# A change to a kernel

A Trainium2 kernel in Tile for eight cores. Each change is traced through the code before it is run; then its result is given, and at the end why.

## The inputs

From the reference program:

~~~python
kernel_name = 'mk_prb_d1_jaxref_r4_87a0d9'
~~~

The reference program's inputs, by name, type and shape, before any split over the cores:

~~~text
L0_attn_x: bfloat16 [2, 2048, 256]
L0_attn_Wq: bfloat16 [256, 256]
L0_attn_bq: bfloat16 [256]
L0_attn_Wk: bfloat16 [256, 256]
L0_attn_bk: bfloat16 [256]
L0_attn_Wv: bfloat16 [256, 256]
L0_attn_bv: bfloat16 [256]
L0_attn_Wo: bfloat16 [256, 256]
L0_attn_bo: bfloat16 [256]
L0_attn_relative_k: bfloat16 [511, 16]
L0_attn_relative_v: bfloat16 [511, 16]
L0_ffn_router_w: bfloat16 [8, 256]
L0_ffn_gate_w: bfloat16 [8, 256, 512]
L0_ffn_gate_b: bfloat16 [8, 512]
L0_ffn_up_w: bfloat16 [8, 256, 512]
L0_ffn_up_b: bfloat16 [8, 512]
L0_ffn_down_w: bfloat16 [8, 512, 256]
L0_ffn_down_b: bfloat16 [8, 256]
~~~

## The kernel

This version passes the check below. Parts that the changes do not touch are left out, as marked.

~~~python
import numpy as np
import concourse.bass as bass
from concourse import mybir
BF = mybir.dt.bfloat16
F32 = mybir.dt.float32
I32 = mybir.dt.int32
ALU = mybir.AluOpType
ACT = mybir.ActivationFunctionType
AX = mybir.AxisListType
ENG = mybir.EngineType
NB = 16
NCH = 8
UMIN = -796
TW = 1308
WMIN = -831
A1W = 768
NW1 = 448
NW2 = 708
EXT = 1535
SUM_LO, SUM_HI = 1e-25, 1e25
def input_shard_spec():
    return {"L0_attn_x": ("core_a", None, None)}
def band_kind(c, rb):
    lo, hi = 256 * c, 256 * c + 255
    if rb * 128 - hi > 255:
        return 1
    if rb * 128 + 127 - lo < -766:
        return -1
    return 0
def consts():
    parts = []
    parts.append(np.eye(128))
# ... lines 33 to 35 left out
    parts.append(bc)
# ... lines 37 to 39 left out
    parts.append(s.reshape(128, 64))
# ... lines 41 to 46 left out
    mk = np.zeros((128, 3, 2))
    for q in range(128):
        k, h2 = q % 32, (q // 32) % 2
        for kind in range(3):
            if k < 16 or (kind == 0 and k == 16) or (kind == 2 and k == 18):
                mk[q, kind, h2] = 1.0
    parts.append(mk.reshape(128, 6))
# ... lines 54 to 58 left out
    parts.append(m32)
# ... lines 60 to 62 left out
    parts.append(m8)
    parts.append(np.ones((128, 1)))
    er = np.zeros((128, 2, 4))
    for a in range(2):
        for j in range(4):
            er[32 * j + 16 + 2 * a, a, j] = 1.0
    parts.append(er.reshape(128, 8))
    return np.concatenate(parts, axis=1).astype(np.float32)
def kernel(tc, ins, outs):
    nc = tc.nc
    out = outs[0]
    x = ins["L0_attn_x"]
    q64 = (nc.sync.partition_id() % 4) * 64
    relk = ins["L0_attn_relative_k"]
    relv = ins["L0_attn_relative_v"]
    CT = nc.inline_tensor(consts(), name="consts_tab")
    per_cm = tc.sbuf_pool(name="per", bufs=1)
    per = per_cm.__enter__()
    work_cm = tc.sbuf_pool(name="work", bufs=2)
    work = work_cm.__enter__()
    dram_cm = tc.tile_pool(name="dram", bufs=1, space=bass.MemoryType.DRAM)
# ... lines 84 to 89 stand in the diff
    ps_s = ps_s_cm.__enter__()
    ps_v_cm = tc.psum_pool(name="ps_v", bufs=1)
    ps_v = ps_v_cm.__enter__()
    ps_m_cm = tc.psum_pool(name="ps_m", bufs=1)
    ps_m = ps_m_cm.__enter__()
    xo = per.tile([128, 4, 256], BF, name="xo")
    for ch in range(2):
        src = x[0].rearrange("(t c r) d -> c r t d", t=4, c=2, r=256)[ch]
        nc.sync.dma_start(out=xo[64 * ch:64 * ch + 64], in_=src[bass.ds(q64, 64)])
    cf = per.tile([128, 353], F32, name="cf")
    nc.scalar.dma_start(out=cf[:], in_=CT[:, :])
    wsb = {}
    for nme in ("Wq", "Wk", "Wv", "Wo"):
        wsb[nme] = pro.tile([128, 2, 256], BF, name="w_" + nme)
    xb = pro.tile([128, NB, 256], BF, name="xb")
    def load_w(nme):
# ... lines 106 to 115 left out
    for a, t in ((0, 0), (1, 510)):
        nc.scalar.dma_start(out=rel8[:, a], in_=relk[t:t + 1].to_broadcast([8, 16]))
# ... lines 118 to 126 left out
    gub = pro.tile([32, 2, 128], BF, name="gub")
    nc.sync.dma_start(out=gub[:, 0], in_=ins["L0_ffn_gate_b"].rearrange("e (f p) -> (e f) p", p=128))
    nc.sync.dma_start(out=gub[:, 1], in_=ins["L0_ffn_up_b"].rearrange("e (f p) -> (e f) p", p=128))
    rk_sb = pro.tile([128, 4, 16], BF, name="rk_sb")
    nc.sync.dma_start(out=rk_sb[:, 0:3], in_=relk[0:384].rearrange("(t p) k -> p t k", p=128))
    nc.sync.dma_start(out=rk_sb[0:127, 3], in_=relk[384:511])
    bv3 = pro.tile([128, 256], BF, name="bv3")
    nc.sync.dma_start(out=bv3[:], in_=ins["L0_attn_bv"][:].unsqueeze(0).to_broadcast([128, 256]))
    rv2 = pro.tile([128, 2, 16], BF, name="rv2")
    for a, t in ((0, 0), (1, 510)):
        nc.sync.dma_start(out=rv2[:, a], in_=relv[t:t + 1].to_broadcast([128, 16]))
    experts = {}
    def load_expert(e):
        gw = wpool.tile([128, 2, 512], BF, name="gw")
        uw = wpool.tile([128, 2, 512], BF, name="uw")
        dw = wpool.tile([128, 4, 256], BF, name="dw")
        nc.sync.dma_start(out=gw[:], in_=ins["L0_ffn_gate_w"][e].rearrange("(k p) f -> p k f", p=128))
        nc.sync.dma_start(out=uw[:], in_=ins["L0_ffn_up_w"][e].rearrange("(k p) f -> p k f", p=128))
        nc.sync.dma_start(out=dw[:], in_=ins["L0_ffn_down_w"][e].rearrange("(k p) f -> p k f", p=128))
        experts[e] = (gw, uw, dw)
    load_expert(0)
    ext_v = dram.tile([EXT, 16], BF, name="ext_v")
    nc.sync.dma_start(out=ext_v[0:257], in_=relv[0:1].to_broadcast([257, 16]))
# ... lines 150 to 155 stand in the diff
    nc.sync.dma_start(out=dbo[0:8], in_=ins["L0_ffn_down_b"][:, :])
    nc.sync.dma_start(out=dbo[8:9], in_=ins["L0_attn_bo"][:].unsqueeze(0))
    rw = pro.tile([8, 256], BF, name="rw")
    nc.sync.dma_start(out=rw[:], in_=ins["L0_ffn_router_w"][:, :])
    cb = per.tile([128, 353], BF, name="cb")
    nc.vector.tensor_copy(cb[:], cf[:])
    identf = cf[:, 0:128]
    ident = cb[:, 0:128]
    bcb = cb[:, 128:256]
    ssel = cb[:, 256:320].rearrange("p (j m) -> p j m", j=2)
    mr = cb[:, 320:324]
    mq = cb[:, 324:328]
    mkf = cf[:, 328:334].rearrange("p (k h) -> p k h", k=3)
    m32 = cf[:, 334:336]
    m8 = cf[:, 336:344]
    onesf = cf[:, 344:345]
    E = per.tile([128, 8, 128], BF, name="E")
    nc.gpsimd.tensor_copy(E[:], cf[:, 345:353].unsqueeze(2).to_broadcast([128, 8, 128]))
    eps = per.tile([128, 1], F32, name="eps")
    nc.vector.memset(eps[:], -0.5)
    def ln_stats(src, n):
        mv = pro.tile([128, n, 2], F32, name="mv%d" % n, bufs=3)
        for j in range(n):
            st = pro.tile([128, 6], F32, name="bnst", bufs=4)
            nc.vector.bn_stats(st[:], src[:, j])
            nc.vector.bn_aggr(mv[:, j], st[:])
        ve = pro.tile([128, n], F32, name="ve%d" % n, bufs=3)
        nc.vector.tensor_scalar_add(ve[:], mv[:, :, 1], 1e-5)
        rs = pro.tile([128, n], F32, name="rs%d" % n, bufs=3)
        nc.gpsimd.tensor_tensor(rs[:], ve[:], eps[:].to_broadcast([128, n]), op=ALU.pow)
        nm = pro.tile([128, n], F32, name="nm%d" % n, bufs=3)
        nc.vector.scalar_tensor_tensor(nm[:], mv[:, :, 0], -1.0, rs[:], ALU.mult, ALU.mult)
        return mv, rs, nm
    rot = [0]
    def misc(shape, dt=F32):
        return ps_m.tile(shape, dt, name="m")
    def psum(shape, dt=F32):
        rot[0] += 1
        k = rot[0] % 4
        return misc(shape, dt) if k == 3 else ps_v.tile(shape, dt, name=("av", "ar0", "ar1")[k])
    mvo, rso, nmo = ln_stats(xo, 4)
    xn_o = pro.tile([128, 4, 256], BF, name="xn_o")
    for t in range(4):
        nc.vector.tensor_scalar(xn_o[:, t], xo[:, t], mvo[:, t, 0:1], rso[:, t:t + 1], ALU.subtract, ALU.mult)
    xnT = per.tile([128, 2, 512], BF, name="xnT")
    pt = psum([128, 2, 512], BF)
    for kt in range(2):
        for t in range(4):
            nc.tensor.transpose(pt[:, kt, 128 * t:128 * t + 128], xn_o[:, t, 128 * kt:128 * kt + 128], ident)
    nc.scalar.copy(xnT[:], pt[:])
    def wT(nme):
        pt = psum([128, 2, 256], BF)
        for o in range(2):
            for kt in range(2):
                nc.tensor.transpose(pt[:, kt, 128 * o:128 * o + 128], wsb[nme][:, o, 128 * kt:128 * kt + 128], ident)
        return pt
    rp = pro.tile([2, 8, 16], BF, name="rp")
    nc.vector.tensor_copy(rp[:], rel2[:].unsqueeze(1).to_broadcast([2, 8, 16]))
# ... lines 214 to 216 left out
    nc.vector.tensor_tensor(bqr[:], bqp[:].unsqueeze(2).to_broadcast([8, 2, 2, 16]), rel8[:].unsqueeze(1).to_broadcast([8, 2, 2, 16]), op=ALU.mult)
    bqs = pro.tile([8, 2, 2], F32, name="bqs")
    nc.vector.reduce_sum(bqs[:], bqr[:], axis=AX.X)
# ... lines 220 to 229 left out
    nc.vector.tensor_tensor(bqr4[:], bq44[:].unsqueeze(2).to_broadcast([4, 4, 2, 16]), rel8[0:4].unsqueeze(1).to_broadcast([4, 4, 2, 16]), op=ALU.mult)
    bqs4 = pro.tile([4, 4, 2], F32, name="bqs4")
    nc.vector.reduce_sum(bqs4[:], bqr4[:], axis=AX.X)
    nc.vector.tensor_copy(bqf[:, :, 16:20:2], bqs4[:])
    bq4 = pro.tile([16, 8, 16], F32, name="bq4")
    nc.vector.tensor_copy(bq4[:], bq16[:].unsqueeze(1).to_broadcast([16, 8, 16]))
    ptf = psum([128, 32])
    nc.tensor.transpose(ptf[:, 0:8], bqd[:].rearrange("t a h k -> t (a h k)"), identf[0:8, 0:8])
    nc.tensor.transpose(ptf[:, 8:12], bkd[:].rearrange("t h k -> t (h k)"), identf[0:4, 0:4])
    nc.tensor.transpose(ptf[:, 12:16], bqf[:].rearrange("t h k -> t (h k)"), identf[0:4, 0:4])
    nc.tensor.transpose(ptf[:, 16:32], bq4[:].rearrange("h r k -> h (r k)"), identf[0:16, 0:16])
    ptb = psum([128, 2], BF)
    nc.tensor.transpose(ptb[:], rp[:].rearrange("t h k -> t (h k)"), ident[0:2, 0:2])
    bias = per.tile([128, 32], F32, name="bias")
    nc.vector.tensor_copy(bias[:], ptf[:])
    kbias = per.tile([128, 4], F32, name="kbias")
    nc.vector.tensor_scalar_mul(kbias[:], bias[:, 8:12], 0.25)
    rcol = pro.tile([128, 2], F32, name="rcol")
    nc.vector.tensor_copy(rcol[:], ptb[:])
    Rsel = pro.tile([128, 8, 2], BF, name="Rsel")
    nc.vector.tensor_tensor(Rsel[:], m8.unsqueeze(2).to_broadcast([128, 8, 2]), rcol[:].unsqueeze(1).to_broadcast([128, 8, 2]), op=ALU.mult)
    bm = pro.tile([128, 2, 8], F32, name="bm")
# ... lines 252 to 258 stand in the diff
    pt = wT("Wq")
    v = pt[:].rearrange("p a (h k) -> p (a h) k", h=16)
    nc.vector.tensor_copy(wqP[:].rearrange("p a h k -> p (a h) k")[:, :, 0:16], v)
    nc.scalar.copy(wqR[:].rearrange("p a h r k -> p (a h) r k"), v.unsqueeze(2).to_broadcast([128, 32, 2, 16]))
    pr = psum([128, 2, 16, 2])
    for kt in range(2):
        for o in range(2):
            nc.tensor.matmul(pr[:, kt, 8 * o:8 * o + 8], wsb["Wq"][:, o, 128 * kt:128 * kt + 128], Rsel[:], start=True, stop=True)
    nc.vector.tensor_copy(wqP[:].rearrange("p a h k -> p (a h) k")[:, :, 16:20:2], pr[:].rearrange("p a h v -> p (a h) v"))
    pt = wT("Wk")
    nc.vector.tensor_copy(wkP[:].rearrange("p a h k -> p (a h) k")[:, :, 0:16], pt[:].rearrange("p a (h k) -> p (a h) k", h=16))
    pt = wT("Wv")
    nc.scalar.copy(wvT[:], pt[:])
    Qf = per.tile([128, 2, 4, 512], BF, name="Qf")
    bmf = pro.tile([128, 2, 4], F32, name="bmf")
    nc.vector.tensor_tensor(bmf[:], bias[:, 12:16].unsqueeze(1).to_broadcast([128, 2, 4]), m32.unsqueeze(2).to_broadcast([128, 2, 4]), op=ALU.mult)
    for hb in range(4):
        pq = psum([128, 512])
        for kt in range(2):
            nc.tensor.matmul(pq[:], wqP[:, kt, 4 * hb:4 * hb + 4].rearrange("p h k -> p (h k)"), xnT[:, kt], start=kt == 0, stop=kt == 1)
        nc.vector.tensor_scalar(Qf[:, 1, hb], pq[:], bias[:, 12 + hb:13 + hb], m32[:, 1:2], ALU.add, ALU.mult)
        nc.scalar.activation(Qf[:, 0, hb], pq[:], ACT.Identity, bias=bmf[:, 0, hb:hb + 1], scale=m32[:, 0:1])
    Kb = per.tile([128, 4, 2048], BF, name="Kb")
    Km = per.tile([128, 4, 2048], BF, name="Km")
    Vb = per.tile([128, NB, 288], BF, name="Vb")
    Vl = per.tile([128, 8, 288], BF, name="Vl")
    Vh = per.tile([128, 12, 288], BF, name="Vh")
    for vt in (Vb, Vh, Vl):
        nc.gpsimd.memset(vt[:, :, 16:272:17], 1.0)
        nc.gpsimd.memset(vt[:, :, 272:288], 1.0)
    bvl = bv3[:].rearrange("p (h k) -> p h k", h=16)
# ... lines 290 to 295 stand in the diff
        for j in range(4):
            if j % 2:
                nc.scalar.activation(xn[:, j], xb[:, 4 * g4 + j], ACT.Identity, bias=nm[:, j:j + 1], scale=rs[:, j:j + 1])
            else:
                nc.vector.tensor_scalar(xn[:, j], xb[:, 4 * g4 + j], mv[:, j, 0:1], rs[:, j:j + 1], ALU.subtract, ALU.mult)
        xbT = pro.tile([128, 2, 512], BF, name="xbT", bufs=2)
        pt = psum([128, 2, 512], BF)
        for kt in range(2):
            for j in range(4):
                nc.tensor.transpose(pt[:, kt, 128 * j:128 * j + 128], xn[:, j, 128 * kt:128 * kt + 128], ident)
        nc.vector.tensor_copy(xbT[:], pt[:])
        cs = slice(512 * g4, 512 * g4 + 512)
        for tp in range(2):
            pk = ps_s.tile([128, 2, 512], F32, name="s")
            for i in range(2):
                tt = 2 * tp + i
                for kt in range(2):
                    nc.tensor.matmul(pk[:, i], wkP[:, kt, 4 * tt:4 * tt + 4, :].rearrange("p h k -> p (h k)"), xbT[:, kt], start=kt == 0, stop=kt == 1)
                nc.scalar.activation(Kb[:, tt, cs], pk[:, i], ACT.Identity, bias=kbias[:, tt:tt + 1], scale=0.25)
        nc.sync.dma_start(out=Km[64:128, :, cs], in_=Kb[0:64, :, cs])
        nc.sync.dma_start(out=Km[0:64, :, cs], in_=Kb[64:128, :, cs])
        for jp in range(2):
            pv = psum([128, 2, 256])
            for i in range(2):
                j = 2 * jp + i
                for kt in range(2):
                    nc.tensor.matmul(pv[:, i], xbT[:, kt, 128 * j:128 * j + 128], wvT[:, kt], start=kt == 0, stop=kt == 1)
            for i in range(2):
                rb = 4 * g4 + 2 * jp + i
# ... lines 325 to 346 stand in the diff
        for kt in range(2):
            for hf in range(2):
                rhs = xnT[:, kt].rearrange("p (c f l) -> p c f l", c=8, f=2)[:, :, hf, :]
                nc.tensor.matmul(pq[64 * hf:64 * hf + 64], wqP[:, kt, 2 * p:2 * p + 2].rearrange("p h k -> p (h k)"), rhs, start=kt == 0, stop=kt == 1)
# ... lines 351 to 358 stand in the diff
                    rhs = xnT[:, kt].rearrange("p (c f g j i) -> p c f g j i", c=8, f=2, g=8, j=2)[:, :, hf, :, j, :]
                    r0 = 64 * hf + 32 * j
                    nc.tensor.matmul(pq[r0:r0 + 32], wqR[:, kt, h].rearrange("p r k -> p (r k)"), rhs, start=kt == 0, stop=kt == 1)
        for j in range(2):
# ... lines 363 to 438 stand in the diff
        if f == 0 and t0 == 0:
            hts[e] = work.tile([128, 4, 512], BF, name="hT", bufs=2)
        hT = hts[e]
        pgu = [pm([128, 512]), pm([128, 512])] if n == 512 else [pm([128, 2, 256])] * 2
        pg, pu = (pgu[0][:], pgu[1][:]) if n == 512 else (pgu[0][:, 0], pgu[0][:, 1])
        for w, po in ((gw, pg), (uw, pu)):
# ... lines 445 to 455 stand in the diff
    def ffn_down(e, tp, pm):
        dw = experts[e][2]
        hT = hts[e]
        pd = pm([128, 2, 256])
        for i in range(2):
            t = 2 * tp + i
            for f in range(4):
                nc.tensor.matmul(pd[:, i], hT[:, f, 128 * t:128 * t + 128], dw[:, f], start=f == 0, stop=f == 3)
            nc.vector.scalar_tensor_tensor(y[:, t], pd[:, i], pw[:, t, e:e + 1], y[:, t], ALU.mult, ALU.add)
    def ffn_quanta(e, pm, n):
# ... lines 466 to 485 stand in the diff
        return ks[0] if ks[0] == ks[1] else 0
    def scores_band(c, rb):
        kind = band_kind(c, rb)
        s = ps_s.tile([128, 2, 16, 32], F32, name="s")
        sf = s[:].rearrange("p f h l -> p f (h l)")
        for p in range(8):
            for hf in range(2):
                K = Kb if p % 2 == hf else Km
                nc.tensor.matmul(
                    sf[:, hf, 64 * p:64 * p + 64],
                    K[64 * hf:64 * hf + 64, p // 2, 128 * rb:128 * rb + 128],
                    Qk[64 * hf:64 * hf + 64, p, c].rearrange("p a b -> p (a b)"),
                    start=p == 0, stop=False, skip_group_check=True)
        if kind == 0:
            for g in range(8):
                u = 128 * rb - 256 * c - 4 * g - UMIN
                for hf in range(2):
                    nc.tensor.matmul(
                        s[:, hf, :, 4 * g:4 * g + 4], T[64 * hf:64 * hf + 64, u:u + 128],
                        Qb[64 * hf:64 * hf + 64, c, g].rearrange("p h i -> p (h i)"),
                        start=False, stop=g == 7, skip_group_check=True)
        else:
            a = (kind + 1) // 2
            for j in range(4):
                for hf in range(2):
                    nc.tensor.matmul(s[:, hf, j:16:4, :], E[:, 4 * a + j, :], Qf[:, a, :, 64 * c + 32 * hf:64 * c + 32 * hf + 32],
                                     start=False, stop=j == 3, skip_group_check=True)
        return s
    def scores_far(cc, rb, jp):
        a = 0 if far(cc, rb) < 0 else 1
        s = ps_s.tile([128, 2, 4, 128], F32, name="s")
        for hb in range(4):
            for j2 in range(2):
                r0 = 32 * (2 * jp + j2)
                nc.tensor.matmul(s[:, j2, hb], Kb[r0:r0 + 32, hb, 128 * rb:128 * rb + 128], Qf[r0:r0 + 32, a, hb, 128 * cc:128 * cc + 128],
                                 start=hb == 0, stop=hb == 3, skip_group_check=True, tile_position=(r0, 0))
        return s
    def flat(ap):
        return ap.rearrange("p a b c -> p (a b c)")
# ... lines 525 to 533 stand in the diff
    def order(cc):
        f = [rb for rb in range(NB) if far(cc, rb)]
        b = [rb for rb in range(NB) if not far(cc, rb)]
        if cc == 0:
            return [8, 9, 10, 11, 12, 13, 14, 15, 0, 6, 1, 7, 2, 3, 4, 5]
        o = []
        while f or b:
            if b:
                o.append(b.pop(0))
            if f and len(f) * 2 >= len(b):
                o.append(f.pop(0))
        return o
    orders = [order(cc) for cc in range(4)]
    bands = [[rb for rb in orders[c // 2] if band_kind(c, rb) == 0] for c in range(NCH)]
    def step_pv(cc, rb, P, acc):
        av, ar = acc
        f = far(cc, rb)
        for h in range(16):
            ct, hb = h % 4, h // 4
            if f:
                V, k0 = (Vl, rb) if f < 0 else (Vh, rb - 4)
                runs = [(V, k0, P[:].rearrange("p i n -> p (i n)")[:, 512 * ct + 128 * hb:512 * ct + 128 * hb + 128], 0, 128)]
            else:
                ks = [band_kind(2 * cc + i, rb) for i in range(2)]
                Pv = P[:].rearrange("p i (f h l) -> p i f h l", f=2, h=16)
                if ks[0] == ks[1]:
                    runs = [(Vb, rb, Pv.rearrange("p i f h l -> p (i f) h l")[:, :, h, :], 0, 128)]
                else:
                    runs = []
                    for i in range(2):
                        V, k0 = ((Vl, rb), (Vb, rb), (Vh, rb - 4))[ks[i] + 1]
                        runs.append((V, k0, Pv[:, i, :, h, :], 64 * i, 64))
            for V, k0, rhs, o, n in runs:
                nc.tensor.matmul(av[32 * ct:32 * ct + 32, 128 * hb + o:128 * hb + o + n], V[:, k0, 17 * h:17 * h + 32], rhs,
                                 start=rb == orders[cc][0] and hb == 0 and o == 0, stop=False, skip_group_check=True)
        for i in range(2):
            c = 2 * cc + i
            if band_kind(c, rb) == 0:
                Pv = P[:, i].rearrange("p (f h l) -> p f h l", f=2, h=16)
                for g in range(8):
                    for hf in range(2):
                        w = 128 * rb - 256 * c - 32 * hf - 4 * g - 3 - WMIN
                        At, w = (A1, w - A1W) if w >= A1W else (A2, w)
                        nc.tensor.matmul(ar[i][64 * hf:64 * hf + 64, 64 * g:64 * g + 64], At[:, 16 * w:16 * w + 64], Pv[:, hf, :, 4 * g:4 * g + 4],
                                         start=rb == bands[c][0] and g == 0, stop=rb == bands[c][-1], skip_group_check=True)
    def finish_steps(cc, acc):
        av, ar = acc
        st = {}
        o2 = work.tile([128, 2, 8, 16, 4], BF, name="o2", bufs=1)
        for i in range(2):
            nc.vector.tensor_tensor(o2[:, i].rearrange("p g h i -> p (g h) i"), ar[i][:].rearrange("p (a i) -> p a i", i=4), mr.unsqueeze(1).to_broadcast([128, 128, 4]), op=ALU.mult)
        def fin2():
            for hb in range(4):
                for hf in range(2):
                    for ct in range(4):
                        h = 4 * hb + ct
# ... lines 590 to 600 stand in the diff
            nc.tensor.matmul(pb[:], bcb, st["hl"][1][:], start=False, stop=True)
# ... lines 602 to 608 stand in the diff
            py = misc([128, 256])
            for hb in range(4):
                nc.tensor.matmul(py[:], st["at"][:, hb], woP[:, hb], start=hb == 0, stop=hb == 3)
            nc.vector.tensor_copy(yat[:, cc], py[:])
# ... lines 613 to 619 stand in the diff
                if far(cc, rb):
                    for j2 in range(2):
                        for k in range(2):
                            for hf in range(2):
                                d = mx[:, k, hf, 2 * i + j2:16:4, :]
                                v = s[:, j2, :, 64 * k + 32 * hf:64 * k + 32 * hf + 32]
                                if rb == 0:
                                    nc.vector.tensor_copy(d, v)
                                else:
                                    nc.vector.tensor_tensor(d, v, d, op=ALU.max)
                else:
                    d, v = flat(mx[:, i]), flat(s[:])
                    if rb == 0:
                        nc.vector.tensor_copy(d, v)
                    else:
                        nc.vector.tensor_tensor(d, v, d, op=ALU.max)
            step_scores(cc, rb, upd)
        for k in range(2):
            c = 2 * cc + k
            m8t = work.tile([128, 8], F32, name="m8t", bufs=1)
            pt = misc([128, 1024], BF)
            mf = flat(mx[:, k])
            for b in range(8):
                nc.tensor.transpose(pt[:, 128 * b:128 * b + 128], mf[:, 128 * b:128 * b + 128], ident)
            nc.vector.reduce_max(m8t[:], pt[:].rearrange("p (k r) -> p k r", k=8), axis=AX.X)
            mn = work.tile([128, 8], BF, name="mn", bufs=1)
            nc.vector.tensor_scalar_mul(mn[:], m8t[:], -1.0)
            nc.sync.dma_start(out=mrow[c].rearrange("(b p) -> p b", p=128), in_=mn[:])
            src = mrow[c:c + 1].rearrange("o (f p a l) -> o f p a l", f=2, p=8, a=2)
            for hf in range(2):
                for h2 in range(2):
                    r = 32 * (2 * hf + h2) + 17
                    if True:
                        nc.sync.dma_start(out=Qk[r:r + 1, :, c, h2, :], in_=src[:, hf, :, h2, :])
            srcf = mrow[c:c + 1].rearrange("o (f b j l) -> o f b j l", f=2, b=4, j=4)
            for j in range(4):
                for hf in range(2):
                    for a in range(2):
# ... lines 658 to 698 stand in the diff
        if e >= 1 and e < 7:
            fillers += [lambda e=e, q0=qs[0]: (load_expert(e + 1), q0())] + qs[1:]
        else:
            fillers += qs
    nfill = len(fillers)
    todo = []
    pvq = []
    accs = {}
# ... lines 707 to 713 stand in the diff
            step_pv(cc, rb, P, accs[cc])
# ... lines 715 to 742 stand in the diff
~~~

## The check

Each version is built for the chip and then run in the instruction-level simulator with its race detector on. The run must end, and the outputs must be finite and agree with the reference within bounds. A version can fail by a data race, a semaphore race, a deadlock, NaN or inf, wrong values, a read of memory that it has not written, or a refusal by the build. The simulator fills memory that was never written with NaN and refuses most reads of bytes that still belong to an earlier tile. Tile gives a tile its slot at its first write; tiles of one tag take their slots in the order in which the code first writes them, while other ready work may be reordered; a deadlock over slots is found when the kernel is built.

## Change 1, to the kernel above

~~~diff
--- before.py
+++ after.py
@@ -84,6 +84,8 @@
     dram = dram_cm.__enter__()
     w_cm = tc.sbuf_pool(name="wts", bufs=2)
     wpool = w_cm.__enter__()
+    mid_cm = tc.sbuf_pool(name="mid", bufs=1)
+    mid = mid_cm.__enter__()
     pro_cm = tc.sbuf_pool(name="pro", bufs=1)
     pro = pro_cm.__enter__()
     ps_s_cm = tc.psum_pool(name="ps_s", bufs=2)
@@ -150,6 +152,13 @@
     nc.sync.dma_start(out=ext_v[257:768], in_=relv[:, :])
     nc.sync.dma_start(out=ext_v[768:1279], in_=relv[:, :])
     nc.sync.dma_start(out=ext_v[1279:1535], in_=relv[510:511].to_broadcast([256, 16]))
+    evf = ext_v[:].rearrange("a k -> (a k)")
+    def load_A(dst, w0, n):
+        base = evf[bass.ds((192 + w0 - q64) * 16, n * 16)]
+        src = bass.AP(base.tensor, base.offset, [[16, 128], [1, n * 16]], runtime_checks=base.runtime_checks, dep_tracking_offset=base.dep_tracking_offset)
+        nc.sync.dma_start(out=dst, in_=src)
+    A1 = per.tile([128, NW1 * 16], BF, name="A1")
+    load_A(A1[:], A1W, NW1)
     load_expert(1)
     load_w("Wo")
     dbo = pro.tile([9, 256], BF, name="dbo")
@@ -252,7 +261,7 @@
     nc.vector.tensor_tensor(bm[:], bias[:, 0:8].unsqueeze(1).to_broadcast([128, 2, 8]), mkf[:, 1].unsqueeze(2).to_broadcast([128, 2, 8]), op=ALU.mult)
     wqP = pro.tile([128, 2, 16, 32], BF, name="wqP")
     wkP = pro.tile([128, 2, 16, 32], BF, name="wkP")
-    wqR = pro.tile([128, 2, 16, 2, 16], BF, name="wqR")
+    wqR = mid.tile([128, 2, 16, 2, 16], BF, name="wqR")
     wvT = pro.tile([128, 2, 256], BF, name="wvT")
     nc.gpsimd.memset(wkP[:], 0.0)
     nc.gpsimd.memset(wqP[:], 0.0)
@@ -290,6 +299,29 @@
     rvb = [rv2[:, a].unsqueeze(1).to_broadcast([128, 16, 16]) for a in range(2)]
     def vview(vt, k):
         return vt[:, k, 0:272].rearrange("p (h k) -> p h k", h=16)[:, :, 0:16]
+    pt = psum([128, 64], BF)
+    for a in range(2):
+        nc.tensor.transpose(pt[:, 32 * a:32 * a + 32], gub[:, a], ident[0:32, 0:32])
+    gu = per.tile([128, 64], F32, name="gu")
+    nc.vector.tensor_copy(gu[:], pt[:])
+    gbh = per.tile([128, 32], F32, name="gbh")
+    nc.vector.tensor_scalar_mul(gbh[:], gu[:, 0:32], 0.5)
+    pt = psum([16, 512], BF)
+    for t in range(4):
+        n = 128 if t < 3 else 127
+        nc.tensor.transpose(pt[:, 128 * t:128 * t + n], rk_sb[0:n, t], ident[0:n, 0:n])
+    extT = pro.tile([16, EXT + 1], BF, name="extT")
+    nc.vector.tensor_copy(extT[:, 257:768], pt[:, 0:511])
+    nc.vector.tensor_copy(extT[:, 768:1279], pt[:, 0:511])
+    nc.vector.tensor_copy(extT[:, 0:257], pt[:, 0:1].to_broadcast([16, 257]))
+    nc.vector.tensor_copy(extT[:, 1279:1536], pt[:, 510:511].to_broadcast([16, 257]))
+    ext_k = dram.tile([16, EXT + 1], BF, name="ext_k")
+    nc.sync.dma_start(out=ext_k[:], in_=extT[:])
+    T = per.tile([128, TW], BF, name="T")
+    for hf in range(2):
+        for i in range(4):
+            r0 = 64 * hf + 16 * i
+            nc.sync.dma_start(out=T[r0:r0 + 16, :], in_=ext_k[:, bass.ds(227 - 32 * hf - i - q64, TW)])
     for g4 in G4:
         mv, rs, nm = ln_stats(xb[:, 4 * g4:4 * g4 + 4], 4)
         xn = pro.tile([128, 4, 256], BF, name="xn", bufs=2)
@@ -325,22 +357,6 @@
                 nc.vector.tensor_tensor(vview(Vb, rb), pv[:, i].rearrange("p (h k) -> p h k", h=16), bvl, op=ALU.add)
                 if rb >= 4:
                     nc.gpsimd.tensor_tensor(vview(Vh, rb - 4), vview(Vb, rb), rvb[1], op=ALU.add)
-    pt = psum([16, 512], BF)
-    for t in range(4):
-        n = 128 if t < 3 else 127
-        nc.tensor.transpose(pt[:, 128 * t:128 * t + n], rk_sb[0:n, t], ident[0:n, 0:n])
-    extT = pro.tile([16, EXT + 1], BF, name="extT")
-    nc.vector.tensor_copy(extT[:, 257:768], pt[:, 0:511])
-    nc.vector.tensor_copy(extT[:, 768:1279], pt[:, 0:511])
-    nc.vector.tensor_copy(extT[:, 0:257], pt[:, 0:1].to_broadcast([16, 257]))
-    nc.vector.tensor_copy(extT[:, 1279:1536], pt[:, 510:511].to_broadcast([16, 257]))
-    ext_k = dram.tile([16, EXT + 1], BF, name="ext_k")
-    nc.sync.dma_start(out=ext_k[:], in_=extT[:])
-    T = per.tile([128, TW], BF, name="T")
-    for hf in range(2):
-        for i in range(4):
-            r0 = 64 * hf + 16 * i
-            nc.sync.dma_start(out=T[r0:r0 + 16, :], in_=ext_k[:, bass.ds(227 - 32 * hf - i - q64, TW)])
     Qk = per.tile([128, 8, 8, 2, 32], BF, name="Qk")
     for p in range(8):
         pq = psum([128, 8, 32])
@@ -351,8 +367,8 @@
         nc.vector.tensor_scalar(Qk[:, p, :, 0, :], pq[:], bias[:, p:p + 1], mkf[:, 1, 0:1], ALU.add, ALU.mult)
         nc.scalar.activation(Qk[:, p, :, 1, :], pq[:], ACT.Identity, bias=bm[:, 1, p:p + 1], scale=mkf[:, 1, 1:2])
     Qb = per.tile([128, 8, 8, 16, 4], BF, name="Qb")
-    for h in range(16):
-        pq = psum([128, 8, 8, 2])
+    def qb_head(h):
+        pq = misc([128, 8, 8, 2])
         for kt in range(2):
             for hf in range(2):
                 for j in range(2):
@@ -363,76 +379,83 @@
             nc.vector.scalar_tensor_tensor(
                 Qb[:, :, :, h, 2 * j:2 * j + 2].rearrange("p c g i -> p (c g) i"), pq[:].rearrange("p c g i -> p (c g) i"), bias[:, 16 + h:17 + h],
                 mq[:, 2 * j:2 * j + 2].unsqueeze(1).to_broadcast([128, 64, 2]), ALU.add, ALU.mult)
-    pt = psum([128, 64], BF)
-    for a in range(2):
-        nc.tensor.transpose(pt[:, 32 * a:32 * a + 32], gub[:, a], ident[0:32, 0:32])
-    gu = per.tile([128, 64], F32, name="gu")
-    nc.vector.tensor_copy(gu[:], pt[:])
-    gbh = per.tile([128, 32], F32, name="gbh")
-    nc.vector.tensor_scalar_mul(gbh[:], gu[:, 0:32], 0.5)
+    pw = per.tile([128, 4, 8], F32, name="pw")
+    y = per.tile([128, 4, 256], F32, name="y")
     xnf = pro.tile([128, 4, 256], F32, name="xnf")
     for t in range(4):
         nc.gpsimd.tensor_scalar(xnf[:, t], xo[:, t], mvo[:, t, 0:1], rso[:, t:t + 1], ALU.subtract, ALU.mult)
-    xnTf = pro.tile([128, 2, 512], F32, name="xnTf")
-    for kt in range(2):
-        pt = psum([128, 512])
+    xnTf = mid.tile([128, 2, 512], F32, name="xnTf")
+    rwf = mid.tile([8, 256], F32, name="rwf")
+    nc.vector.tensor_copy(rwf[:], rw[:])
+    dbf = mid.tile([9, 256], F32, name="dbf")
+    nc.vector.tensor_copy(dbf[:], dbo[:])
+    rwT = mid.tile([128, 2, 8], F32, name="rwT")
+    lgT = mid.tile([8, 512], F32, name="lgT")
+    pf = mid.tile([128, 4, 9], F32, name="pf")
+    nc.vector.memset(pf[:], 1.0)
+    pfT = mid.tile([9, 4, 128], F32, name="pfT")
+    def router_x(kt):
+        pt = misc([128, 512])
         for t in range(4):
             nc.tensor.transpose(pt[:, 128 * t:128 * t + 128], xnf[:, t, 128 * kt:128 * kt + 128], identf)
-        nc.scalar.copy(xnTf[:, kt], pt[:])
-    rwf = pro.tile([8, 256], F32, name="rwf")
-    nc.vector.tensor_copy(rwf[:], rw[:])
-    rwT = pro.tile([128, 2, 8], F32, name="rwT")
-    pt = psum([128, 2, 8])
+        nc.vector.tensor_copy(xnTf[:, kt], pt[:])
     for kt in range(2):
-        nc.tensor.transpose(pt[:, kt], rwf[:, 128 * kt:128 * kt + 128], identf[0:8, 0:8])
-    nc.vector.tensor_copy(rwT[:], pt[:])
-    pw = per.tile([128, 4, 8], F32, name="pw")
-    lg = pro.tile([128, 4, 8], F32, name="lg")
-    pt = psum([128, 4, 8])
-    for t in range(4):
+        router_x(kt)
+    def router_w():
+        pt = misc([128, 2, 8])
         for kt in range(2):
-            nc.tensor.matmul(pt[:, t], xnTf[:, kt, 128 * t:128 * t + 128], rwT[:, kt], start=kt == 0, stop=kt == 1)
-    nc.vector.tensor_copy(lg[:], pt[:])
-    top = pro.tile([128, 4, 8], F32, name="top")
-    for t in range(4):
-        nc.vector.max(top[:, t], lg[:, t])
-    ex = pro.tile([128, 4, 8], F32, name="ex")
-    nc.vector.tensor_tensor(ex[:], lg[:], top[:, :, 0:1].to_broadcast([128, 4, 8]), op=ALU.subtract)
-    nc.scalar.activation(ex[:], ex[:], ACT.Exp)
-    mk = pro.tile([128, 4, 8], F32, name="mk")
-    nc.vector.tensor_tensor(mk[:], lg[:], top[:, :, 1:2].to_broadcast([128, 4, 8]), op=ALU.is_ge)
-    z = pro.tile([128, 4, 2], F32, name="z")
-    nc.vector.reduce_sum(z[:, :, 0:1], ex[:], axis=AX.X)
-    nc.vector.tensor_tensor(ex[:], ex[:], mk[:], op=ALU.mult)
-    nc.vector.reduce_sum(z[:, :, 1:2], ex[:], axis=AX.X)
-    den = pro.tile([128, 4, 1], F32, name="den")
-    nc.vector.scalar_tensor_tensor(den[:], z[:, :, 0:1], 1e-9, z[:, :, 1:2], ALU.mult, ALU.add)
-    nc.vector.reciprocal(den[:], den[:])
-    pf = pro.tile([128, 4, 9], F32, name="pf")
-    nc.vector.memset(pf[:], 1.0)
-    nc.vector.tensor_tensor(pf[:, :, 0:8], ex[:], den[:].to_broadcast([128, 4, 8]), op=ALU.mult)
-    nc.vector.tensor_scalar_mul(pw[:], pf[:, :, 0:8], 0.5)
-    dbf = pro.tile([9, 256], F32, name="dbf")
-    nc.vector.tensor_copy(dbf[:], dbo[:])
-    y = per.tile([128, 4, 256], F32, name="y")
-    pfT = pro.tile([9, 4, 128], F32, name="pfT")
-    pt = psum([9, 4, 128])
-    for t in range(4):
-        nc.tensor.transpose(pt[:, t], pf[:, t], identf)
-    nc.vector.tensor_copy(pfT[:], pt[:])
-    for t in range(4):
-        pt = psum([128, 256])
-        nc.tensor.matmul(pt[:], pfT[:, t], dbf[:], start=True, stop=True)
-        nc.vector.tensor_tensor(y[:, t], pt[:], xo[:, t], op=ALU.add)
+            nc.tensor.transpose(pt[:, kt], rwf[:, 128 * kt:128 * kt + 128], identf[0:8, 0:8])
+        nc.vector.tensor_copy(rwT[:], pt[:])
+    def router_l():
+        pt = misc([8, 512])
+        for kt in range(2):
+            nc.tensor.matmul(pt[:], rwT[:, kt], xnTf[:, kt], start=kt == 0, stop=kt == 1)
+        nc.vector.tensor_copy(lgT[:], pt[:])
+    def router_p():
+        lg = mid.tile([128, 4, 8], F32, name="lg")
+        pt = misc([128, 4, 8])
+        for t in range(4):
+            nc.tensor.transpose(pt[:, t], lgT[:, 128 * t:128 * t + 128], identf[0:8, 0:8])
+        nc.vector.tensor_copy(lg[:], pt[:])
+        top = mid.tile([128, 4, 8], F32, name="top")
+        for t in range(4):
+            nc.vector.max(top[:, t], lg[:, t])
+        ex = mid.tile([128, 4, 8], F32, name="ex")
+        nc.vector.tensor_tensor(ex[:], lg[:], top[:, :, 0:1].to_broadcast([128, 4, 8]), op=ALU.subtract)
+        nc.scalar.activation(ex[:], ex[:], ACT.Exp)
+        mk = mid.tile([128, 4, 8], F32, name="mk")
+        nc.vector.tensor_tensor(mk[:], lg[:], top[:, :, 1:2].to_broadcast([128, 4, 8]), op=ALU.is_ge)
+        z = mid.tile([128, 4, 2], F32, name="z")
+        nc.vector.reduce_sum(z[:, :, 0:1], ex[:], axis=AX.X)
+        nc.vector.tensor_tensor(ex[:], ex[:], mk[:], op=ALU.mult)
+        nc.vector.reduce_sum(z[:, :, 1:2], ex[:], axis=AX.X)
+        den = mid.tile([128, 4, 1], F32, name="den")
+        nc.vector.scalar_tensor_tensor(den[:], z[:, :, 0:1], 1e-9, z[:, :, 1:2], ALU.mult, ALU.add)
+        nc.vector.reciprocal(den[:], den[:])
+        nc.vector.tensor_tensor(pf[:, :, 0:8], ex[:], den[:].to_broadcast([128, 4, 8]), op=ALU.mult)
+        nc.vector.tensor_scalar_mul(pw[:], pf[:, :, 0:8], 0.5)
+    def router_t():
+        pt = misc([9, 4, 128])
+        for t in range(4):
+            nc.tensor.transpose(pt[:, t], pf[:, t], identf)
+        nc.vector.tensor_copy(pfT[:], pt[:])
+    def router_y(tp):
+        pt = misc([128, 2, 256])
+        for i in range(2):
+            t = 2 * tp + i
+            nc.tensor.matmul(pt[:, i], pfT[:, t], dbf[:], start=True, stop=True)
+            nc.vector.tensor_tensor(y[:, t], pt[:, i], xo[:, t], op=ALU.add)
     woc = pro.tile([128, 2, 16, 32], BF, name="woc")
     nc.gpsimd.memset(woc[:], 0.0)
     nc.gpsimd.tensor_copy(woc[:].rearrange("p o h k -> p (o h) k")[:, :, 0:16], wsb["Wo"][:].rearrange("p o (h k) -> p (o h) k", h=16))
     woP = per.tile([128, 4, 256], BF, name="woP")
-    pt = psum([128, 4, 256], BF)
-    for hb in range(4):
-        for o in range(2):
-            nc.tensor.transpose(pt[:, hb, 128 * o:128 * o + 128], woc[:, o, 4 * hb:4 * hb + 4, :].rearrange("p h k -> p (h k)"), ident)
-    nc.vector.tensor_copy(woP[:], pt[:])
+    def wo_t():
+        pt = misc([128, 4, 256], BF)
+        for hb in range(4):
+            for o in range(2):
+                nc.tensor.transpose(pt[:, hb, 128 * o:128 * o + 128], woc[:, o, 4 * hb:4 * hb + 4, :].rearrange("p h k -> p (h k)"), ident)
+        nc.vector.tensor_copy(woP[:], pt[:])
+    wo_t()
     hts = {}
     def ffn_up(e, f, pm, t0, n):
         gw, uw, _ = experts[e]
@@ -445,11 +468,11 @@
             for kt in range(2):
                 nc.tensor.matmul(po, w[:, kt, 128 * f:128 * f + 128], xnT[:, kt, t0:t0 + n], start=kt == 0, stop=kt == 1)
         j = 4 * e + f
-        th = work.tile([128, 512], BF, name="th")
+        th = work.tile([128, 256], BF, name="th", bufs=4)
         nc.scalar.activation(th[:, 0:n], pg, ACT.Tanh, bias=gbh[:, j:j + 1], scale=0.5)
-        ub = work.tile([128, 512], BF, name="ub")
+        ub = work.tile([128, 256], BF, name="ub", bufs=3)
         nc.vector.tensor_scalar_add(ub[:, 0:n], pu, gu[:, 32 + j:33 + j])
-        a1 = work.tile([128, 512], BF, name="a1")
+        a1 = work.tile([128, 256], BF, name="a1", bufs=4)
         nc.vector.scalar_tensor_tensor(a1[:, 0:n], pg, gu[:, j:j + 1], ub[:, 0:n], ALU.add, ALU.mult)
         nc.gpsimd.tensor_scalar_add(th[:, 0:n], th[:, 0:n], 1.0)
         nc.gpsimd.tensor_tensor(hT[:, f, t0:t0 + n], th[:, 0:n], a1[:, 0:n], op=ALU.mult)
@@ -466,20 +489,14 @@
         return [lambda f=f, t0=t0: ffn_up(e, f, pm, t0, n) for t0 in range(0, 512, n) for f in range(4)] + [lambda tp=tp: ffn_down(e, tp, pm) for tp in range(2)]
     for rb in range(8):
         nc.gpsimd.tensor_tensor(vview(Vl, rb), vview(Vb, rb), rvb[0], op=ALU.add)
-    evf = ext_v[:].rearrange("a k -> (a k)")
-    def load_A(dst, w0, n):
-        base = evf[bass.ds((192 + w0 - q64) * 16, n * 16)]
-        src = bass.AP(base.tensor, base.offset, [[16, 128], [1, n * 16]], runtime_checks=base.runtime_checks, dep_tracking_offset=base.dep_tracking_offset)
-        nc.sync.dma_start(out=dst, in_=src)
-    A1 = per.tile([128, NW1 * 16], BF, name="A1")
-    load_A(A1[:], A1W, NW1)
     pro_cm.__exit__(None, None, None)
     late_cm = tc.sbuf_pool(name="late", bufs=1, reuse_waits="tile")
     late = late_cm.__enter__()
     A2 = late.tile([128, NW2 * 16], BF, name="A2")
     load_A(A2[:], 0, NW2)
     yat = late.tile([128, 4, 256], F32, name="yat")
-    yo = late.tile([128, 4, 256], BF, name="yo")
+    yo = late.tile([128, 1026], BF, name="yo")
+    nc.vector.memset(yo[:], 0.0)
     rng = late.tile([128, 4, 2], F32, name="rng")
     def far(cc, rb):
         ks = [band_kind(2 * cc + a, rb) for a in range(2)]
@@ -525,9 +542,13 @@
     def step_scores(cc, rb, use):
         for i in range(2):
             use(i, scores_far(cc, rb, i) if far(cc, rb) else scores_band(2 * cc + i, rb))
-    def step_exp(cc, rb, name="P", bufs=4):
-        P = late.tile([128, 2, 1024], BF, name=name, bufs=bufs)
-        step_scores(cc, rb, lambda i, s: nc.scalar.activation(P[:, i], flat(s[:]), ACT.Exp))
+    def step_exp(cc, rb, mid=None):
+        P = late.tile([128, 2, 1024], BF, name="P", bufs=4)
+        def use(i, s):
+            nc.scalar.activation(P[:, i], flat(s[:]), ACT.Exp)
+            if i == 0 and mid:
+                mid()
+        step_scores(cc, rb, use)
         return P
     def alloc_acc():
         return ps_v.tile([128, 512], F32, name="av"), [ps_v.tile([128, 512], F32, name="ar%d" % i) for i in range(2)]
@@ -590,11 +611,13 @@
                         for i in range(2):
                             o = 128 * hb + 64 * i + 32 * hf
                             nc.tensor.matmul(av[32 * ct:32 * ct + 32, o:o + 32], ssel[:, hf], o2[:, i, :, h, :], start=False, stop=True, skip_group_check=True)
+            avs = work.tile([128, 512], F32, name="avs", bufs=1)
+            nc.vector.tensor_copy(avs[:], av[:])
             hi = work.tile([128, 512], BF, name="hi", bufs=1)
-            nc.vector.tensor_copy(hi[:], av[:])
+            nc.vector.tensor_copy(hi[:], avs[:])
             lo = work.tile([128, 512], BF, name="lo", bufs=1)
-            nc.vector.tensor_tensor(lo[:], av[:], hi[:], op=ALU.subtract)
-            st["hl"] = hi, lo
+            nc.vector.tensor_tensor(lo[:], avs[:], hi[:], op=ALU.subtract)
+            st["hl"] = hi, lo, avs
         def fin3():
             pb = misc([128, 512])
             nc.tensor.matmul(pb[:], bcb, st["hl"][0][:], start=True, stop=False)
@@ -602,7 +625,7 @@
             rc = work.tile([128, 512], F32, name="rc", bufs=1)
             nc.vector.reciprocal(rc[:], pb[:])
             st["at"] = work.tile([128, 4, 128], BF, name="at", bufs=1)
-            nc.vector.tensor_tensor(st["at"][:].rearrange("p b l -> p (b l)"), av[:], rc[:], op=ALU.mult)
+            nc.vector.tensor_tensor(st["at"][:].rearrange("p b l -> p (b l)"), st["hl"][2][:], rc[:], op=ALU.mult)
             nc.vector.reduce_max(rng[:, cc, 0:1], rc[:], axis=AX.X)
             nc.vector.tensor_reduce(rng[:, cc, 1:2], rc[:], axis=AX.X, op=ALU.min)
         def fin4():
@@ -613,7 +636,7 @@
         return [fin2, fin3, fin4]
     mrow = dram.tile([NCH, 1024], BF, name="mrow")
     def redo(cc):
-        mxt = late.tile([128, 2, 1024], BF, name="Pg", bufs=1)
+        mxt = late.tile([128, 2, 1024], BF, name="P", bufs=4)
         mx = mxt[:].rearrange("p i (f h l) -> p i f h l", f=2, h=16)
         for rb in range(NB):
             def upd(i, s):
@@ -658,41 +681,48 @@
                         nc.sync.dma_start(out=Qf[32 * j + 17:32 * j + 18, a, :, 64 * c + 32 * hf:64 * c + 32 * hf + 32], in_=srcf[:, hf, :, j, :])
         acc = alloc_acc()
         for rb in orders[cc]:
-            step_pv(cc, rb, step_exp(cc, rb, "Pg", 1), acc)
+            step_pv(cc, rb, step_exp(cc, rb), acc)
         for stp in finish_steps(cc, acc):
             stp()
-    def guard(ccs):
+    def send(t):
+        src = yo[:, 256 * t:256 * t + 258]
+        every = late.tile([128, 8, 258], BF, name="every", bufs=2)
+        with tc.collective(replica_groups=[list(range(8))], shared_outs=[every[:]], sems=1) as cl:
+            (recv,) = cl.sems
+            cl.remote_dma_broadcast_einops(every[:], src, remote_sem=recv, repeat="R p f -> S p R f")
+            cl.wait_inc(recv, 16, acquire=[every[:]])
+        return every
+    ov = out[:, :, :].rearrange("b (t c q r) d -> b t c r q d", t=4, c=2, q=4)
+    def store(every, t, engs):
+        k = 0
+        for ch in range(2):
+            for b in range(2):
+                engs[k % len(engs)].dma_start(out=ov[b, t, ch], in_=every[64 * ch:64 * ch + 64, 4 * b:4 * b + 4, 0:256])
+                k += 1
+    def combine(ts):
+        for t in ts:
+            nc.vector.tensor_tensor(yo[:, 256 * t:256 * t + 256], y[:, t], yat[:, t], op=ALU.add)
+    def check_range():
         mm = work.tile([128, 2], F32, name="mm")
-        nc.vector.reduce_max(mm[:, 0:1], rng[:, ccs[0]:ccs[-1] + 1, 0], axis=AX.X)
-        nc.vector.tensor_reduce(mm[:, 1:2], rng[:, ccs[0]:ccs[-1] + 1, 1], axis=AX.X, op=ALU.min)
-        ok = work.tile([128, 2], F32, name="ok")
-        nc.vector.tensor_scalar(ok[:, 0:1], mm[:, 0:1], 1.0 / SUM_LO, None, ALU.is_le)
-        nc.vector.scalar_tensor_tensor(ok[:, 1:2], mm[:, 1:2], 1.0 / SUM_HI, ok[:, 0:1], ALU.is_ge, ALU.mult)
+        nc.vector.reduce_max(mm[:, 0:1], rng[:, :, 0], axis=AX.X)
+        nc.vector.tensor_reduce(mm[:, 1:2], rng[:, :, 1], axis=AX.X, op=ALU.min)
+        ok = work.tile([128, 1], F32, name="ok")
+        nc.vector.tensor_scalar(ok[:], mm[:, 0:1], 1.0 / SUM_LO, None, ALU.is_le)
+        nc.vector.scalar_tensor_tensor(yo[:, 1024:1025], mm[:, 1:2], 1.0 / SUM_HI, ok[:], ALU.is_ge, ALU.mult)
+    def guard(every):
+        okc = work.tile([128, 1], F32, name="okc")
+        nc.vector.tensor_reduce(okc[:], every[:, :, 256], axis=AX.X, op=ALU.min)
         pc = misc([1, 1])
-        nc.tensor.matmul(pc[:], ok[:, 1:2], onesf, start=True, stop=True)
+        nc.tensor.matmul(pc[:], okc[:], onesf, start=True, stop=True)
         cnt = work.tile([1, 1], I32, name="cnt")
         nc.vector.tensor_copy(cnt[:], pc[:])
         rv = nc.values_load(cnt[0:1, 0:1], min_val=0, max_val=128)
-        with tc.If(rv < 128, preferred_fallthrough_block=False):
-            for cc in ccs:
+        with tc.If(rv < 128):
+            for cc in range(4):
                 redo(cc)
-    def combine_and_send(ts):
-        n = len(ts)
-        for t in ts:
-            nc.vector.tensor_tensor(yo[:, t], y[:, t], yat[:, t], op=ALU.add)
-        every = late.tile([128, 8, n * 256], BF, name="every%d" % n)
-        with tc.collective(replica_groups=[list(range(8))], shared_outs=[every[:]], sems=1) as cc:
-            (recv,) = cc.sems
-            cc.remote_dma_broadcast_einops(every[:], yo[:, ts[0]:ts[0] + n].rearrange("p t d -> p (t d)"), remote_sem=recv, repeat="R p f -> S p R f")
-            cc.wait_inc(recv, 16, acquire=[every[:]])
-        ov = out[:, :, :].rearrange("b (t c q r) d -> b t c r q d", t=4, c=2, q=4)
-        k = 0
-        for i, t in enumerate(ts):
-            for ch in range(2):
-                for b in range(2):
-                    eng = (nc.sync, nc.scalar)[k % 2] if n == 1 else nc.sync
-                    k += 1
-                    eng.dma_start(out=ov[b, t, ch], in_=every[64 * ch:64 * ch + 64, 4 * b:4 * b + 4, 256 * i:256 * i + 256])
+            for t in range(4):
+                combine([t])
+                store(send(t), t, [nc.sync])
     fillers = []
     for e in range(8):
         qs = ffn_quanta(e, misc, 256)
@@ -707,7 +737,7 @@
     man_cm = tc.manual_schedule(engines={ENG.PE, ENG.Activation})
     man_cm.__enter__()
     def drain_pv(keep, most):
-        while len(pvq) > keep and most > 0 and not todo:
+        while len(pvq) > keep and most > 0 and not (todo and todo[0].__name__ == "fin2"):
             cc, rb, P = pvq.pop(0)
             if rb == orders[cc][0]:
                 accs[cc] = alloc_acc()
@@ -715,28 +745,40 @@
             most -= 1
             if rb == orders[cc][-1]:
                 todo.extend(finish_steps(cc, accs[cc]))
+    early = [lambda h=h: qb_head(h) for h in range(16)]
+    route = [router_w, router_l, router_p, router_t] + [lambda tp=tp: router_y(tp) for tp in range(2)]
+    for i, r in enumerate(route):
+        fillers.insert(2 * i + 1, r)
+    nfill = len(fillers)
     def fill(k):
-        if fillers and nfill - len(fillers) < nfill * (k + 1) / 57:
+        if fillers and nfill - len(fillers) < nfill * (k + 1) / 60:
             fillers.pop(0)()
     for k in range(64):
         cc, rb = k // NB, orders[k // NB][k % NB]
-        pvq.append((cc, rb, step_exp(cc, rb)))
-        fill(k)
+        if k < 8:
+            for _ in range(2):
+                early.pop(0)()
+        else:
+            fill(k)
+        pvq.append((cc, rb, step_exp(cc, rb, mid=lambda: fill(k) if k >= 8 else None)))
         if todo:
             todo.pop(0)()
-            if k > 48 and not todo:
-                guard([0, 1, 2])
         drain_pv(1, 2)
-        fill(k)
-        if k == 58:
+        if k == 57:
             while fillers:
                 fillers.pop(0)()
-            combine_and_send([0, 1, 2])
+        if k in (58, 60, 62):
+            t = (k - 58) // 2
+            combine([t])
+            store(send(t), t, [nc.sync])
     drain_pv(0, 9)
     while todo:
         todo.pop(0)()
-    guard([3])
-    combine_and_send([3])
+    check_range()
+    combine([3])
+    last = send(3)
+    store(last, 3, [nc.sync, nc.scalar])
+    guard(last)
     man_cm.__exit__(None, None, None)
-    for cm in (ps_m_cm, ps_v_cm, ps_s_cm, late_cm, w_cm, dram_cm, work_cm, per_cm):
+    for cm in (ps_m_cm, ps_v_cm, ps_s_cm, late_cm, mid_cm, w_cm, dram_cm, work_cm, per_cm):
         cm.__exit__(None, None, None)
~~~

### Trace

1. The diff by hunks.
   - New pool `mid` opens between `wts` and `pro`.
   - `load_A` and the `A1` load move up behind the `ext_v` writes.
   - `wqR` moves from `pro` to `mid`.
   - The `gu`/`gbh` block and the `extT`/`ext_k`/`T` block move ahead of the `g4` loop.
   - The `Qb` loop becomes `qb_head(h)` on `misc`.
   - The router becomes closures over `mid` tiles. Its logits are now computed as `lgT` [8,512] and transposed back.
   - `th`, `ub` and `a1` shrink to 256 columns with more buffers.
   - `yo` becomes [128,1026] and is zeroed.
   - `step_exp` takes a `mid` callback, and tag `Pg` is merged into `P`.
   - `avs` is a copy of `av`.
   - `every` becomes one tag, [128,8,258], `bufs=2`, with four sends.
   - One guard runs at the end, and its `If` holds `redo`, `combine`, `send` and `store`.
   - The main loop interleaves `early` and `route`, and `drain_pv` relaxes its stop.

2. Space while `late` is live, each tile rounded up to 32 B per partition.
   - `per`: xo 2048, cf 1440, cb 736, E 2048, xnT 2048, bias 128, kbias 32, Qf 8192, Kb and Km 32768, Vb 9216, Vl 4608, Vh 6912, T 2624, Qk and Qb 16384, gu and gbh 384, A1 14336, pw 128, y 4096, woP 2048, eps 32. Sum 110208.
   - `work`: hT 8192, th 2048, ub 1536, a1 2048, o2 2048, avs 2048, hi and lo 2048, rc 2048, at 1024, small tiles 320. Sum 23360.
   - `wts`: 12288.
   - `mid`: 2048+4096+1024+1024+64+2048+160+2048+512+64 = 13088.
   - `late`: A2 22656, yat 4096, yo 2080, rng 32, every 8256, P 16384. Sum 53504.
   - Total 212448. The Trainium skill's page on SBUF gives 224 − 16 = 208 KiB, or 212992. It fits by a few hundred bytes, provided no left-out line adds a `per` or `work` tile. While `pro` is live, about 54,000 B remain for its roughly 40 KB.

3. PSUM. `ps_s` is 2 × 2 banks, `ps_v` 3 and `ps_m` 1, which is eight. The new `misc` shapes [8,512] F32, [9,4,128] F32, [128,2,256] F32 and [128,4,256] BF are each 2048 B, one bank. None spills.

4. Does a deferred closure read a closed `pro` tile? `qb_head` reads `wqR` (mid) and `xnT`, `bias`, `mq` (per). `router_w` reads `rwf`, `router_l` reads `xnTf` and `rwT`, `router_p` writes `lg` to `den`, `router_t` reads `pf`, and `router_y` reads `pfT`, `dbf` and `xo`. All are `mid` or `per`. `router_x` and `wo_t`, which read `xnf` and `woc`, run before `pro_cm.__exit__`. No stale read follows.

5. Is `Qb` complete before a band step? For k<8, `early.pop(0)()` runs twice, so 16 heads are done by k=7. `order(0)` begins 8…15. At rb=8, c=0 gives 1024−255=769>255, and c=1 gives 513>255, so both have kind 1 and `scores_far` uses `Kb` and `Qf`. The first band step is k=8 (rb=0), after head 15. The heads are written in time.

6. Router order. For e=0 the quanta are U0..U7, D0, D1. Inserting at 1,3,5,7,9,11 gives U0 w U1 l U2 p U3 t U4 y0 U5 y1 U6 U7 D0 D1. `pw` and all four rows of `y` are therefore written before `y[:, t]` accumulates in D0. `pf` column 8 stays 1.0 from the memset. The logits use lhsT [128,8] and rhs [128,512], giving [8,512]; each transpose of [8,128] gives [128,8]. The shapes agree. In `router_y`, the second `start=True` in the bank clears bits, not data, per the Trainium skill's page on PSUM, so `pt[:, 0]` survives, and Tile orders the vector read against the same-bank write.

7. Does the earlier release of `av` lose data or lock slots? At k=16 the last cc=0 step is drained and `todo` becomes fin2, fin3, fin4. `drain_pv` stops on `todo[0].__name__ == "fin2"`. At k=17 fin2 issues its matmuls and `nc.vector.tensor_copy(avs[:], av[:])`; only then may a cc=1 step call `alloc_acc`. fin3 now reads `st["hl"][2]`, not `av`. `ar` was consumed into `o2` in `finish_steps`. Every reader of the old slots precedes the new first write. `P` has four slots and `pvq` holds at most two or three. No cycle forms.

8. Can the callback inside `step_exp` lock `misc`? `fill(k)` runs between the two score tiles, after the first tile's Exp is issued. Each filler writes its one `misc` tile and issues that tile's readers before the next filler starts. PE and Activation keep code order, and no `misc` reader depends on the second score tile. The parameter named `mid` hides the pool only inside `step_exp`; `router_p` sees the pool. Closed.

9. Moved loads. `ext_v` rows 0..1534 are written above `load_A`. With q64 from 0 to 192, the base row is 768..960, and the last row is at most 960+127+447=1534, inside 1535. `T` starts at column 227−32·hf−i−q64, at least 0 for hf=1, i=3, q64=192, and at most 227+1308=1535 ≤ 1536. `rk_sb`, `gub` and `ident` all precede their moved readers.

10. Sends. `src = yo[:, 256t:256t+258]`; for t=0 the two tail columns are zeros, and for t=3 they are 1024 (flag) and 1025 (zero). Column 256 is read only from `last`. For t<3 the tail overlaps what `combine([t+1])` writes; that is a tile-tracked write after the send's read, and those received columns are never stored. cc=2 ends: drained at k=48, fin4 at k=51. Fillers are flushed at k=57. So combines at 58, 60 and 62 find `y` and `yat` complete.

11. `every` has two slots: t=2 reuses t=0's. Could a peer overwrite a slot still being stored? `shared_outs=[every[:]]` gives the collective the buffer as an owned output, and the Tile notes speak of a collective's ready signals that peers wait for, so a peer's write follows the local release. The stores take 0:256 of ranks 4b..4b+3 as [64,4,256], matching `ov[b, t, ch]`.

12. Could cores take different branches and hang at the collectives inside `If`? `okc` is the minimum over all eight ranks of column 256, identical data on every core, so `rv` agrees everywhere. On healthy inputs each flag is 1.0, the ones-matmul gives 128 and the block is skipped. Whether the builder accepts a collective inside `tc.If` is not settled by printed lines.

13. Weighing. No certain fault was met. The riskiest new accesses are the reuse of `every` by remote writes, held by `shared_outs` and `acquire=[every[:]]`, and the few hundred bytes of SBUF left. Collectives in the conditional block are the residual build or hang risk. The forecast is a pass.

Verdict before the run: it passes the check (chance of passing: 73 in 100).

### Result

The version passed the check.

## Why change 1 passed

A near version read memory that it had not written, or went out of bounds:

~~~text
concourse.bass_interp.WorkerFailure: Worker process crashed during simulation: 1 (exit code 1), 2 (exit code 1), 3 (exit code 1), 4 (exit code 1), 5 (exit code 1), 6 (exit code 1), 7 (exit code 1), 8 (exit code 1)
Worker 1 raised RuntimeError: Attempt to read data for sbuf tensor y_696 (id: 117) accessed memory that's uninitialized
(The other workers' errors are in this exception's `raised`, and on stderr.)
~~~

From that version to this one:

~~~diff
--- before.py
+++ after.py
@@ -747,5 +747,8 @@
                 todo.extend(finish_steps(cc, accs[cc]))
     early = [lambda h=h: qb_head(h) for h in range(16)]
-    early += [router_w, router_l, router_p, router_t] + [lambda tp=tp: router_y(tp) for tp in range(2)]
+    route = [router_w, router_l, router_p, router_t] + [lambda tp=tp: router_y(tp) for tp in range(2)]
+    for i, r in enumerate(route):
+        fillers.insert(2 * i + 1, r)
+    nfill = len(fillers)
     def fill(k):
         if fillers and nfill - len(fillers) < nfill * (k + 1) / 60:
@@ -756,7 +759,4 @@
             for _ in range(2):
                 early.pop(0)()
-        elif early:
-            early.pop(0)()
-            fill(k)
         else:
             fill(k)
~~~

The easiest place to break is the order between `router_y`, which first writes `y`, and `ffn_down`, which reads `y[:, t]` as an accumulator.

The near version kept the routers in `early`. From k=8 each step popped one router, and `fill(k)` was called twice: before the step and again inside `step_exp`. Its quota did not hold it back: 80·13/60 is about 17 at k=12. Eight up-quanta therefore went at k=8 to 11. At k=12 `router_y(0)` ran, then `ffn_down(0, 0)` on rows 0 and 1. The callback then issued `ffn_down(0, 1)` on rows 2 and 3, whose writer, `router_y(1)`, came only at k=13. The message names `y_696` as uninitialized, which fits; the row is likely, since the message does not give it.

In the passing version `fillers.insert(2 * i + 1, r)` puts the routers in the same list. It begins U0 w U1 l U2 p U3 t U4 y0 U5 y1 U6 U7 D0 D1, so both `router_y` precede D0 whatever the pop rate. `nfill = len(fillers)` recounts to 86. The deciding rule comes from the message: a vector read of unwritten SBUF bytes, as of `y` here, is refused. The order comes from the code. The pass itself settles nothing about a chip.

The trace in hindsight. The forecast was right. Step 6 decided it: it listed the filler order and found `pw` and all four rows of `y` written before D0. The SBUF total of 212448 B recounts correctly, but step 2 rested on left-out lines adding no `per` or `work` tile. Step 11 leaned on ready signals described only in general terms; the pass supports the slot reuse in the simulator. Step 12's build doubt is settled: the collectives inside `tc.If` were accepted. How that arm behaves stays open: it was likely not run, since the trace's healthy count of 128 skips it.

To carry over. When work that first writes a tile is moved into interleaved queues, list the merged issue order and check that every first write precedes the accumulating read; one list fixes that order, while two queues popped at different rates may not.
